# A change to a kernel

A Trainium2 kernel in raw Bass. Each change is traced through the code before it is run; then its result is given, and at the end why.

## The inputs

From the reference program:

~~~python
kernel_name = 'mk_adj_ffn_d4_adj_r2_64be09'
~~~

The reference program's inputs, by name, type and shape:

~~~text
x: float32 [128, 128, 128]
adj: float32 [128, 128, 128]
L0_gnn_W: float32 [128, 128]
L0_gnn_b: float32 [128]
L0_gnn_alpha: float32 []
L0_ffn_Wg: float32 [128, 8]
L0_ffn_bg: float32 [8]
L0_ffn_bias: float32 [8]
L0_ffn_W1: float32 [8, 128, 256]
L0_ffn_b1: float32 [8, 256]
L0_ffn_W2: float32 [8, 256, 128]
L0_ffn_b2: float32 [8, 128]
L1_gnn_W_rel: float32 [128, 128]
L1_gnn_b_rel: float32 [128]
L1_gnn_W_root: float32 [128, 128]
L1_gnn_ln_gamma: float32 [128]
L1_gnn_ln_beta: float32 [128]
L1_ffn_W1: float32 [128, 512]
L1_ffn_b1: float32 [512]
L1_ffn_Wg: float32 [512, 8]
L1_ffn_bg: float32 [8]
L1_ffn_Wd: float32 [8, 512, 128]
L1_ffn_bd: float32 [8, 128]
L2_gnn_gamma: float32 [128]
L2_gnn_beta: float32 [128]
L2_gnn_W_self: float32 [128, 128]
L2_gnn_W_neigh: float32 [128, 128]
L2_ffn_attention_mask: float32 [8, 1, 1, 2048]
L2_ffn_wr: float32 [128, 1]
L2_ffn_br: float32 [1]
L2_ffn_w1: float32 [128, 512]
L2_ffn_b1: float32 [512]
L2_ffn_w2: float32 [512, 128]
L2_ffn_b2: float32 [128]
L3_gnn_W1: float32 [5, 128, 256]
L3_gnn_b1: float32 [5, 256]
L3_gnn_W2: float32 [5, 256, 128]
L3_gnn_b2: float32 [5, 128]
L3_gnn_fusion_w: float32 [5]
L3_ffn_W_gat: float32 [128, 16]
L3_ffn_att_src: float32 [4, 4]
L3_ffn_att_dst: float32 [4, 4]
L3_ffn_b_gat: float32 [16]
L3_ffn_ln_gamma: float32 [16]
L3_ffn_ln_beta: float32 [16]
L3_ffn_W1: float32 [4, 128, 256]
L3_ffn_b1: float32 [4, 256]
L3_ffn_W2: float32 [4, 256, 128]
L3_ffn_b2: float32 [4, 128]
L3_ffn_edge_index: int32 [2, 524288]
~~~

## The kernel

This version passes the check below. Parts that the changes do not touch are left out, as marked.

~~~python
from contextlib import ExitStack
import concourse.bass as bass
import numpy as np
from concourse import mybir
F32, BF16 = mybir.dt.float32, mybir.dt.bfloat16
I32, U32 = mybir.dt.int32, mybir.dt.uint32
ALU, ACT, AX = mybir.AluOpType, mybir.ActivationFunctionType, mybir.AxisListType
P = 128
B, N, D = 128, 128, 128
NODES = B * N
EDGES = 524288
G = 4
NET_TURNS = B // G
NORMS = 10
HIDS, YS = 24, 16
# ... lines 16 to 25 left out
BIG, HUGE = 1e30, 3e38
# ... lines 27 to 48 stand in the diff
        ("L3_ffn_att_src", HE), ("L3_ffn_att_dst", HE), ("L3_ffn_b_gat", HE), ("L3_ffn_ln_gamma", HE),
# ... lines 50 to 61 left out
def build(nc, x_in, adj_in, adjT_in, edges, rows_in_dram, consts_in, expert_biases, mats, out):
# ... lines 63 to 69 stand in the diff
    carry_rows = nc.dram_tensor("carry_rows", (P, 2 * CARRY), F32).ap()
    with ExitStack() as ctx:
        def sb(name, shape, dt=F32, stack=ctx):
            return stack.enter_context(nc.sbuf_tensor(name, shape, dt))
        def bank(name, shape=(P, 512)):
            return ctx.enter_context(nc.psum_tensor(name, list(shape), F32))
        def sem(name):
            return ctx.enter_context(nc.semaphore(name))
        T = bank("T")
# ... lines 79 to 86 stand in the diff
        for name, n in CONSTS:
            const[name] = consts[:, at:at + n]
            at += n
        ident, iota, before, earlier, falling, cut_row = (
# ... lines 91 to 97 left out
        (wt0, wg0, w1_0, w2_0, w_rel, w_root, w1_1, wg1, wd_1, w_self, w_neigh, wr, w1_2, w2_2, w1_3, w2_3, w_gat,
         w1_4, w2_4, b1_0, b1_1, b1_2, b1_3, b1_4) = (mat[name] for name, _ in MATS)
        b2_0 = sb("b2_0", [G * 8, G * D])
# ... lines 101 to 108 stand in the diff
        eps = sb("eps", [P, 1])
        one = sb("one", [P, 1])
# ... lines 111 to 119 stand in the diff
        ZT, NBT, AGT = (sb(n, [P, G * N]) for n in ("ZT", "NBT", "AGT"))
# ... lines 121 to 140 left out
        bits = sb("bits", [P, CHUNK], I32)
        bitsf = bits[:, :].bitcast(F32)
        with ExitStack() as sorting:
            POS_t = sb("POS", [P, TILES], F32, sorting)
            VAL_t = sb("VAL", [P, TILES], F32, sorting)
# ... lines 146 to 163 stand in the diff
        owner_row = sb("owner_row", [P, ROW])
        end_place, end_part = sb("end_place", [P, P], I32), sb("end_part", [P, P], I32)
# ... lines 166 to 182 left out
        denominator = sb("denominator", [P, G, HEADS])
        agg = sb("agg", [P, G, HE])
        tail_gate = sb("tail_gate", [P, G, EXPERTS])
        scattered = [sem(f"scattered{i}") for i in range(4)]
        indices_loaded = [sem(f"indices_loaded{i}") for i in range(2)]
        gathered = [sem(f"gathered{i}") for i in range(2)]
        states_stored = [sem(f"states_stored{i}") for i in range(2)]
        vector_ticks, variance_ready, deviation_ready, vector_steps = (
            sem(n) for n in ("vector_ticks", "variance_ready", "deviation_ready", "vector_steps"))
        outputs_ready, outputs_used, adj_loaded, adj_rows_used = (
            sem(n) for n in ("outputs_ready", "outputs_used", "adj_loaded", "adj_rows_used"))
        degrees_ready, degree_roots_ready, x_loaded, results_stored = (
            sem(n) for n in ("degrees_ready", "degree_roots_ready", "x_loaded", "results_stored"))
# ... lines 196 to 213 left out
        pre_ready, softplus_steps, joint_mixed_ready, joint_mixed_copied = (
            sem(n) for n in ("pre_ready", "softplus_steps", "joint_mixed_ready", "joint_mixed_copied"))
        joint_hidden_ready, joint_hidden_done, joint_values_ready, joint_values_copied = (
            sem(n) for n in ("joint_hidden_ready", "joint_hidden_done", "joint_values_ready", "joint_values_copied"))
        joints_stacked, joints_ready, edges_loaded, loops_made = (
# ... lines 219 to 258 stand in the diff
            link(ins)
            eng.sem_inc(vector_ticks, 1)
# ... lines 261 to 278 left out
        def vector_network(eng, t, slot):
            count = [0]
            def link(ins):
                ins.then_inc(vector_steps, 1)
                count[0] += 1
                eng.wait_ge(vector_steps, t * NET_STEPS + count[0])
# ... lines 285 to 429 left out
            for k, name in enumerate(("L3_ffn_att_src", "L3_ffn_att_dst")):
# ... lines 431 to 434 left out
                    link(ins)
# ... lines 436 to 442 stand in the diff
            def evacuate(k, dst):
                eng.wait_ge(turned, t * 8 + k)
                eng.activation(dst[:, :], T[:, :], ACT.Copy).then_inc(turned_copied, 1)
            def hidden(n, func, bias):
                eng.wait_ge(hidden_ready, t * HIDS + n + 1)
                eng.activation(HT[:, n % 4, :], HP[n % 2][:, :], func, bias=bias).then_inc(hidden_done, 1)
            def gate_columns(k):
                eng.wait_ge(gates_turned, t * 2 + k)
                eng.activation(CT[:, :], T[0:G * 8, 0:P], ACT.Copy).then_inc(gate_columns_ready, 1)
            eng.wait_ge(degrees_ready, t + 1)
# ... lines 453 to 480 stand in the diff
            evacuate(6, NBT)
# ... lines 482 to 485 left out
            eng.wait_ge(softplus_steps, t * 2 + 1)
# ... lines 487 to 496 stand in the diff
            eng.wait_ge(joint_mixed_ready, t + 1)
            eng.activation(UT[:, :], T[:, 0:GROUPS * GJ], ACT.Copy).then_inc(joint_mixed_copied, 1)
# ... lines 499 to 509 left out
        def tensor_network(eng, t, slot):
# ... lines 511 to 517 left out
            def hidden(n, w, src):
                if n >= 2:
                    eng.wait_ge(hidden_done, t * HIDS + n - 1)
                eng.matmul(HP[n % 2][:, :], w, src[:, :], start=True, stop=True).then_inc(hidden_ready, 1)
# ... lines 522 to 645 left out
        def hold(eng, sem, value, ticks):
            eng.wait_ge(sem, value)
            eng.sem_inc(ticks, 1)
# ... lines 649 to 659 left out
        def sync_network(eng, t, more=True):
            if more:
                hold(eng, adj_rows_used, t + 1, sync_ticks)
                load_adj(eng, t + 1)
                hold(eng, x_used, t + 1, sync_ticks)
                load_x(eng, t + 1)
                hold(eng, mixed2_ready, t + 1, sync_ticks)
                load_adjT(eng, t + 1)
            hold(eng, joints_ready, t + 1, sync_ticks)
            for g in range(G):
                eng.dma_start(ZS[g * JOINTS:(g + 1) * JOINTS, :], Z[0:JOINTS, g, :]).then_inc(joints_stacked, 16)
            if more:
                hold(eng, joint_degrees_ready, t + 1, sync_ticks)
                load_blocks(eng, t + 1)
            hold(eng, fused_ready, t + 1, sync_ticks)
            for g in range(G):
                eng.dma_start(FB[:, g, :], F[g * JOINTS:(g + 1) * JOINTS, :]).then_inc(fused_back, 16)
            hold(eng, table_ready, t + 1, sync_ticks)
            eng.dma_start(table[bass.ds(t * G * N, G * N), :].rearrange("(g n) c -> n g c", g=G),
                          TAB[:, :, :]).then_inc(results_stored, 16)
# ... lines 680 to 686 stand in the diff
            link(eng.tensor_copy(VAL.bitcast(I32)[:, 0:LOOPS], loop_ids[:, :]))
            for c in range(0, TILES, CHUNK):
                cs = slice(c, c + CHUNK)
                link(eng.tensor_scalar(bits[:, :], POS.bitcast(I32)[:, cs], 7, None, ALU.logical_shift_right))
                link(eng.tensor_copy(high[:, cs], bits[:, :]))
                link(eng.tensor_scalar(bits[:, :], POS.bitcast(I32)[:, cs], 127, None, ALU.bitwise_and))
# ... lines 693 to 701 stand in the diff
        def vector_count(eng, t):
            for u in range(UNROLL):
                b = u % 2
                eng.wait_ge(pairs_counted, t * UNROLL + max(u - 1, 0) + FREE)
                onehot_of(eng, OH[:, b, :, :], digit, t * (4 * UNROLL) + 4 * u)
                onehot_of(eng, OH2[:, b, :, :], high, t * (4 * UNROLL) + 4 * u).then_inc(pairs_ready, 1)
        def tensor_count(eng, t):
            for u in range(UNROLL):
                b = u % 2
                eng.wait_ge(pairs_ready, t * UNROLL + u + 1)
                for k in range(4):
                    ins = eng.matmul(T[:, 0:P], OH[:, b, :, k], OH2[:, b, :, k], start=False, stop=False,
                                     skip_group_check=True)
                ins.then_inc(pairs_counted, 1)
        def vector_bases(eng, link):
# ... lines 717 to 821 stand in the diff
                link(eng.tensor_tensor(begun[:, :, :], first_place[:, :].unsqueeze(1).broadcast_to([P, OWN, P]), cuts,
# ... lines 823 to 902 left out
        def vector_scan_turn(eng, t, more=True):
            count = [0]
            def link(ins):
                ins.then_inc(scan_steps, 1)
                count[0] += 1
                eng.wait_ge(scan_steps, t * SCAN_STEPS + count[0] + 2)
# ... lines 909 to 919 left out
        def pool_gather(eng, t):
            for h in range(2):
                hold(eng, sources_ready, t * 2 + h + 1, pool_ticks)
                hold(eng, states_ready, t * 2 + h + FREE, pool_ticks)
                for j in range(SPAN):
                    eng.indirect_dma_start(rows_in[:, h, j * ROW:(j + 1) * ROW], None, table,
                                           bass.IndirectOffsetOnAxis(source[:, h, j:j + 1].bitcast(U32), 0),
                                           bounds_check=NODES - 1, oob_is_err=False).then_inc(gathered[h], 16)
        def load_indices(eng, t, h):
            eng.dma_start(indices[:, h, :], order_rows[:, bass.ds((t * 2 + h) * SPAN, SPAN)]).then_inc(indices_loaded[h], 16)
        def sync_scan(eng, t, more=True):
# ... lines 931 to 985 left out
            def link(ins):
                ins.then_inc(tail_steps, 1)
                count[0] += 1
                eng.wait_ge(tail_steps, t * TAIL_STEPS + count[0])
# ... lines 990 to 1080 left out
        def tensor_tail(eng, t):
            def hidden(n):
                if n >= 2:
                    eng.wait_ge(tail_hidden_done, t * 8 + n - 1 + FREE)
                eng.matmul(HP[n % 2][:, :], w1_4[:, n * D:(n + 1) * D], ZT[:, :], start=True, stop=True)\
                    .then_inc(tail_hidden_ready, 1)
# ... lines 1087 to 1114 left out
        def sync_tail(eng, t, more=True):
# ... lines 1116 to 1121 left out
            eng.dma_start(out[bass.ds(t * G, G)].rearrange("g n d -> n g d"), XIN[:, :, :]).then_inc(out_stored, 16)
        def pool_setup(eng):
# ... lines 1124 to 1131 stand in the diff
                .then_inc(edges_loaded, 16)
            eng.dma_start(VAL.bitcast(I32)[:, LOOPS:TILES], edges[0].rearrange("(p c) -> p c", p=P))\
# ... lines 1134 to 1137 left out
            for name, _ in MATS:
                eng.dma_start(mat[name][:, :], mats[name]).then_inc(weights_loaded, 16)
            eng.wait_ge(cleared, 1)
            for tile, bias, n in ((b2_0, 0, 8), (b2_1, 1, 8), (b2_4, 2, EXPERTS)):
                for g in range(G):
                    eng.dma_start(tile[g * n:(g + 1) * n, g * D:(g + 1) * D], expert_biases[bias])\
# ... lines 1144 to 1151 stand in the diff
            eng.memset(b2_0[:, :], 0.0)
# ... lines 1153 to 1161 stand in the diff
            eng.memset(eps[:, :], EPS)
# ... lines 1163 to 1169 stand in the diff
            eng.tensor_scalar(share[:, :], fusion, share_sum[:, 0:1], None, ALU.subtract).then_inc(fusion_shifted, 1)
# ... lines 1171 to 1175 left out
# ... lines 1176 to 1212 stand in the diff
                sync_scan(sp, t)
# ... lines 1214 to 1216 left out
            sp.wait_ge(carry_ready, 1)
            sp.dma_start(carry_rows, carry_out[:, :]).then_inc(carry_stored, 16)
# ... lines 1219 to 1221 left out
            sp.wait_ge(out_stored, NET_TURNS * 16 + FREE)
            sp.wait_ge(results_stored, NET_TURNS * 48 + FREE)
            for h in range(2):
                sp.wait_ge(states_stored[h], SCAN_TURNS * 16 + FREE)
            for done in scattered:
                sp.wait_ge(done, SCATTERS * 256)
# ... lines 1228 to 1238 stand in the diff
                                    bounds_check=NODES - 1, oob_is_err=False).then_inc(owner_row_loaded, 16)
            with pool.Fori(0, SCAN_TURNS) as t:
                pool_gather(pool, t)
            for h in range(2):
                pool.wait_ge(states_stored[h], SCAN_TURNS * 16 + FREE)
            pool.wait_ge(carry_stored, 16)
            with pool.Fori(0, NET_TURNS) as t:
                pool_tail(pool, t)
        @block.scalar
# ... lines 1248 to 1256 stand in the diff
            act.activation(chain[:, 0, :], chain[:, 0, :], ACT.Exp)
            act.activation(chain[:, 2, :], chain[:, 2, :], ACT.Exp).then_inc(chain_exps_ready, 1)
# ... lines 1259 to 1261 left out
        def _(dve):
            chain_count = [0]
            def link(ins):
                ins.then_inc(vector_links, 1)
                chain_count[0] += 1
                dve.wait_ge(vector_links, chain_count[0])
            def first_link(ins, n=[0]):
# ... lines 1269 to 1288 stand in the diff
            with dve.Fori(0, SCAN_TURNS - 1) as t:
# ... lines 1290 to 1295 left out
        def _(pe):
            pe.wait_ge(bf_consts_ready, 1)
# ... lines 1298 to 1300 left out
            pe.matmul(T[:, 0:P], zeros_b[:, :], zeros_b[:, :], start=False, stop=True,
# ... lines 1302 to 1309 stand in the diff
            with pe.Fori(0, NET_TURNS) as t:
                tensor_tail(pe, t)
def kernel(**inputs):
# ... lines 1313 to 1342 left out
    tables = {
        "ident": np.eye(P, dtype=np.float32), "iota": np.tile(np.arange(P, dtype=np.float32), (P, 1)),
        "before": lower.T, "earlier": lower, "falling": np.tile(np.arange(8, 0, -1, dtype=np.float32), (P, 1)),
# ... lines 1346 to 1363 left out
~~~

## The check

Each version is built for the chip and then run in the instruction-level simulator with its race detector on. The run must end, and the outputs must be finite and agree with the reference within bounds. A version can fail by a data race, a semaphore race, a deadlock, NaN or inf, wrong values, a read of memory that it has not written, or a refusal by the build. The simulator fills memory that was never written with NaN and refuses most reads of bytes that still belong to an earlier tile. The race detector takes semaphore waits and drains, with what follows from them, as order. Queue order serves between TensorE's matmuls and transposes, except in the row-tile case below; on another engine it does not order a compute instruction's write after an earlier compute instruction's read, whatever the distance. It also counts as data races, when nothing orders them, two engines on one PSUM bank and 32-partition quadrant, reads included; two matmuls from different row tiles of one tiling mode into one bank and quadrant; and two Pool instructions in which different Q7 cores both read or both write the same 16 partitions, the cores being counted from each operand's start partition. A wait on an engine's compute instruction covers its earlier compute instructions. Most reads of SBUF or PSUM bytes last written under another tensor's name are refused, padding included.

## Change 1, to the kernel above

~~~diff
--- before.py
+++ after.py
@@ -27,22 +27,20 @@
 LOOPS = NODES // P
 TILES = LOOPS + EDGES // P
 PLACES = TILES * P
-BLOCKS = TILES // P
 WIDTH = PLACES // P
 CHUNK = TILES // 4
 UNROLL = 4
 TURNS = TILES // (4 * UNROLL)
 SCATTERS = TILES // 32
-LOOP_BIT = 1 << 21
-EMPTY = 1 << 22
 FAR = 1 << 20
 SPAN = 64
 SCAN_TURNS = WIDTH // (2 * SPAN)
 OWN = 32
+TILES_FREE = 8
 FREE = 1
 SLOTS = 22
 RANK_NETS = TURNS // SLOTS
-NET_STEPS, RANK_STEPS, SCAN_STEPS, TAIL_STEPS = 95, 5, 30, 39
+NET_STEPS, RANK_STEPS, SCAN_STEPS, TAIL_STEPS = 95, 2, 30, 39
 ROWS = [("L0_gnn_b", D), ("L0_gnn_alpha", 1), ("L0_ffn_bg", 8), ("L0_ffn_bias", 8), ("L1_gnn_ln_gamma", D),
         ("L1_gnn_ln_beta", D), ("L1_gnn_b_rel", D), ("L1_ffn_bg", 8), ("L2_gnn_gamma", D), ("L2_gnn_beta", D),
         ("L2_ffn_br", 1), ("L2_ffn_b2", D), ("L3_gnn_b2", GROUPS * D), ("L3_gnn_fusion_w", GROUPS),
@@ -63,7 +61,6 @@
     table = nc.dram_tensor("table", (NODES, ROW), F32).ap()
     x_mid = nc.dram_tensor("x_mid", (NET_TURNS, P, G * D), F32).ap()
     zT_mid = nc.dram_tensor("zT_mid", (NET_TURNS, P, G * D), F32).ap()
-    by_low = nc.dram_tensor("by_low", (PLACES, 1), F32).ap()
     order = nc.dram_tensor("order", (PLACES, 1), I32).ap()
     order_rows = order.rearrange("(p c) o -> p (c o)", p=P)
     state_rows = nc.dram_tensor("state_rows", (P, WIDTH * ROW), F32).ap()
@@ -79,8 +76,8 @@
         HP = [bank(f"HP{i}") for i in range(2)]
         Y = [bank(f"Y{i}", (P, 4, D)) for i in range(2)]
         T4 = T[:, :].rearrange("p (g d) -> p g d", g=4)
-        RP = [bank(f"RP{i}") for i in range(2)]
-        RT = bank("RT", (P, 4, P))
+        KEYS, LOOK, NEXT = bank("KEYS"), bank("LOOK"), bank("NEXT", (P, P))
+        TURNED = LOOK[:, 0:2 * P].bitcast(BF16)
         consts = sb("consts", [P, CONST_TOTAL])
         at = 0
         const = {}
@@ -101,8 +98,7 @@
         b2_1 = sb("b2_1", [G * 8, G * D])
         b2_4 = sb("b2_4", [G * EXPERTS, G * D])
         wr_wide = sb("wr_wide", [P, P])
-        before_b = sb("before_b", [P, P], BF16)
-        ones_b = sb("ones_b", [P, P], BF16)
+        ident_b, ident128_b = sb("ident_b", [P, P], BF16), sb("ident128_b", [P, P], BF16)
         zeros_b = sb("zeros_b", [P, P], BF16)
         ones = sb("ones", [P, P])
         zeros = sb("zeros", [P, P])
@@ -111,9 +107,9 @@
         gate_bias0 = sb("gate_bias0", [P, 8])
         share = sb("share", [P, GROUPS])
         share_sum = sb("share_sum", [P, 1])
-        count, countT = sb("count", [P, P]), sb("countT", [P, P])
+        count = sb("count", [P, P])
         totals = sb("totals", [P, P])
-        base_low, base_high = sb("base_low", [P, P]), sb("base_high", [P, P])
+        base_high = sb("base_high", [P, P])
         first_place, last_place = sb("first_place", [P, P]), sb("last_place", [P, P])
         XIN, A, AT, X, Z, H, XS, NB, R, W, SP = (
             sb(n, [P, G, D]) for n in ("XIN", "A", "AT", "X", "Z", "H", "XS", "NB", "R", "W", "SP"))
@@ -146,18 +142,17 @@
             POS, VAL = POS_t[:, :], VAL_t[:, :]
             digit = sb("digit", [P, TILES], BF16, sorting)
             high = sb("high", [P, TILES], BF16, sorting)
-            bits2 = sb("bits2", [P, CHUNK], I32, sorting)
             loop_ids = sb("loop_ids", [P, LOOPS], I32, sorting)
             OH = sb("OH", [P, 2, P, 4], BF16, sorting)
             OH2 = sb("OH2", [P, 2, P, 4], BF16, sorting)
             iota4 = sb("iota4", [P, P, 4], BF16, sorting)
-            picked = sb("picked", [P, 4, P], F32, sorting)
-            places = sb("places", [P, 4, P], F32, sorting)
-            run = sb("run", [P, 2, P], F32, sorting)
-            place16 = sb("place16", [P, 16], F32, sorting)
-            skip16 = sb("skip16", [P, 16], F32, sorting)
+            OHT = sb("OHT", [P, 4 * P], F32, sorting)
+            picked = sb("picked", [P, 8, P], F32, sorting)
+            next_place = sb("next_place", [P, 2, P], F32, sorting)
+            place16, equal16, skip16, key16 = (sb(n, [P, 16], F32, sorting)
+                                               for n in ("place16", "equal16", "skip16", "key16"))
             stage_place = sb("stage_place", [P, 2, 16], I32, sorting)
-            stage_value = sb("stage_value", [P, 2, 16], F32, sorting)
+            stage_value = sb("stage_value", [P, 2, 16], I32, sorting)
         begun = sb("begun", [P, OWN, P], BF16)
         begun_sum = sb("begun_sum", [P, P])
         owner = sb("owner", [P, 1], I32)
@@ -219,40 +214,39 @@
             sem(n) for n in ("joints_stacked", "joints_ready", "edges_loaded", "loops_made"))
         pairs_counted, pairs_ready, counts_ready, count_copied = (
             sem(n) for n in ("pairs_counted", "pairs_ready", "counts_ready", "count_copied"))
-        sums_ready, count_turned, count_turn_copied, rank_steps = (
-            sem(n) for n in ("sums_ready", "count_turned", "count_turn_copied", "rank_steps"))
-        onehots_ready, prefixes_ready, totals_ready, ranks_taken = (
-            sem(n) for n in ("onehots_ready", "prefixes_ready", "totals_ready", "ranks_taken"))
-        places_ready, staged, blocks_turned_copied, sorted_loaded = (
-            sem(n) for n in ("places_ready", "staged", "blocks_turned_copied", "sorted_loaded"))
-        blocks_turned, begun_ready, owner_ready, owner_written = (
-            sem(n) for n in ("blocks_turned", "begun_ready", "owner_ready", "owner_written"))
-        ends_ready, owner_row_loaded, states_ready, sources_ready = (
-            sem(n) for n in ("ends_ready", "owner_row_loaded", "states_ready", "sources_ready"))
-        exponents_ready, exps_ready, scan_steps, chain_in_ready = (
-            sem(n) for n in ("exponents_ready", "exps_ready", "scan_steps", "chain_in_ready"))
-        chain_turned, chain_exponents_ready, chain_exps_ready, chain_ready = (
-            sem(n) for n in ("chain_turned", "chain_exponents_ready", "chain_exps_ready", "chain_ready"))
-        chain_back, carry_ready, node_rows_used, tail_staged = (
-            sem(n) for n in ("chain_back", "carry_ready", "node_rows_used", "tail_staged"))
-        node_rows_loaded, tail_steps, node_exponents_ready, node_exps_ready = (
-            sem(n) for n in ("node_rows_loaded", "tail_steps", "node_exponents_ready", "node_exps_ready"))
-        agg_variance_ready, agg_deviation_ready, tail_gap_ready, tail_gap_exp_ready = (
-            sem(n) for n in ("agg_variance_ready", "agg_deviation_ready", "tail_gap_ready", "tail_gap_exp_ready"))
-        tail_gate_ready, tail_x_loaded, tail_outputs_ready, tail_outputs_used = (
-            sem(n) for n in ("tail_gate_ready", "tail_x_loaded", "tail_outputs_ready", "tail_outputs_used"))
-        tail_bias_ready, out_stored, out_ready, tail_hidden_ready = (
-            sem(n) for n in ("tail_bias_ready", "out_stored", "out_ready", "tail_hidden_ready"))
-        tail_hidden_done, tail_gates_turned, tail_gate_columns_ready, tail_z_loaded = (
-            sem(n) for n in ("tail_hidden_done", "tail_gates_turned", "tail_gate_columns_ready", "tail_z_loaded"))
-        free, consts_loaded, weights_loaded, cleared = (
-            sem(n) for n in ("free", "consts_loaded", "weights_loaded", "cleared"))
+        sums_ready, places_begun, rank_steps, tile_counted = (
+            sem(n) for n in ("sums_ready", "places_begun", "rank_steps", "tile_counted"))
+        ranks_taken, onehots_ready, keys_ready, equals_taken = (
+            sem(n) for n in ("ranks_taken", "onehots_ready", "keys_ready", "equals_taken"))
+        lookups_ready, places_ready, onehots_turned, turned_onehots_copied = (
+            sem(n) for n in ("lookups_ready", "places_ready", "onehots_turned", "turned_onehots_copied"))
+        next_copied, staged, begun_ready, owner_ready = (
+            sem(n) for n in ("next_copied", "staged", "begun_ready", "owner_ready"))
+        owner_written, ends_ready, owner_row_loaded, states_ready = (
+            sem(n) for n in ("owner_written", "ends_ready", "owner_row_loaded", "states_ready"))
+        sources_ready, exponents_ready, exps_ready, scan_steps = (
+            sem(n) for n in ("sources_ready", "exponents_ready", "exps_ready", "scan_steps"))
+        chain_in_ready, chain_turned, chain_exponents_ready, chain_exps_ready = (
+            sem(n) for n in ("chain_in_ready", "chain_turned", "chain_exponents_ready", "chain_exps_ready"))
+        chain_ready, chain_back, carry_ready, node_rows_used = (
+            sem(n) for n in ("chain_ready", "chain_back", "carry_ready", "node_rows_used"))
+        tail_staged, node_rows_loaded, tail_steps, node_exponents_ready = (
+            sem(n) for n in ("tail_staged", "node_rows_loaded", "tail_steps", "node_exponents_ready"))
+        node_exps_ready, agg_variance_ready, agg_deviation_ready, tail_gap_ready = (
+            sem(n) for n in ("node_exps_ready", "agg_variance_ready", "agg_deviation_ready", "tail_gap_ready"))
+        tail_gap_exp_ready, tail_gate_ready, tail_x_loaded, tail_outputs_ready = (
+            sem(n) for n in ("tail_gap_exp_ready", "tail_gate_ready", "tail_x_loaded", "tail_outputs_ready"))
+        tail_outputs_used, tail_bias_ready, out_stored, out_ready = (
+            sem(n) for n in ("tail_outputs_used", "tail_bias_ready", "out_stored", "out_ready"))
+        tail_hidden_ready, tail_hidden_done, tail_gates_turned, tail_gate_columns_ready = (
+            sem(n) for n in ("tail_hidden_ready", "tail_hidden_done", "tail_gates_turned", "tail_gate_columns_ready"))
+        tail_z_loaded, consts_loaded, weights_loaded, cleared = (
+            sem(n) for n in ("tail_z_loaded", "consts_loaded", "weights_loaded", "cleared"))
         places_blanked, bf_consts_ready, fusion_shifted, fusion_exp_ready = (
             sem(n) for n in ("places_blanked", "bf_consts_ready", "fusion_shifted", "fusion_exp_ready"))
-        weights_ready0, carry_stored, done, vector_links = (
-            sem(n) for n in ("weights_ready0", "carry_stored", "done", "vector_links"))
-        sync_ticks, pool_ticks = (
-            sem(n) for n in ("sync_ticks", "pool_ticks"))
+        weights_ready0, carry_stored, vector_links, sync_ticks = (
+            sem(n) for n in ("weights_ready0", "carry_stored", "vector_links", "sync_ticks"))
+        pool_ticks = sem("pool_ticks")
         def vector_norms(eng, t, src, dst, k, link, last_signal=None):
             for g in range(G):
                 ins = eng.bn_stats(stats[:, g, :], src[:, g, :])
@@ -436,7 +430,7 @@
                 else:
                     ins.then_inc(table_ready, 1)
             assert count[0] == NET_STEPS, count[0]
-        def scalar_network(eng, t):
+        def scalar_network(eng, t, slot):
             def root(k):
                 eng.wait_ge(variance_ready, t * NORMS + k)
                 eng.activation(deviation[:, :], moments[:, :, 1], ACT.Sqrt, bias=eps[:, 0:1]).then_inc(deviation_ready, 1)
@@ -453,28 +447,42 @@
             eng.activation(degree_root[:, :], degree[:, :], ACT.Sqrt).then_inc(degree_roots_ready, 1)
             root(1)
             evacuate(1, ZT)
+            slot()
             root(2)
             evacuate(2, ZT)
-            for n in range(4):
+            for n in range(2):
+                hidden(n, ACT.Relu, b1_0[:, n:n + 1])
+            slot()
+            for n in range(2, 4):
                 hidden(n, ACT.Relu, b1_0[:, n:n + 1])
             eng.wait_ge(gate_gap_ready, t + 1)
             eng.activation(gap_exp[:, :], top[:, 1, :], ACT.Exp).then_inc(gate_exp_ready, 1)
-            for n in range(4, 16):
-                eng.wait_ge(outputs_ready, t * YS + n // 2 - 1)
-                hidden(n, ACT.Relu, b1_0[:, n:n + 1])
+            slot()
+            for e in range(1, 8):
+                if e < 7:
+                    for n in (2 * e + 2, 2 * e + 3):
+                        eng.wait_ge(outputs_ready, t * YS + n // 2 - 1)
+                        hidden(n, ACT.Relu, b1_0[:, n:n + 1])
+                slot()
             gate_columns(1)
             root(3)
             root(4)
             evacuate(3, ZT)
             eng.wait_ge(mixed1_ready, t + 1)
             eng.activation(AGT[:, :], Y[0][:, :, :].rearrange("p g n -> p (g n)"), ACT.Copy).then_inc(mixed1_copied, 1)
+            slot()
             root(5)
             evacuate(4, ZT)
             for n in range(4):
                 hidden(16 + n, ACT.Gelu, b1_1[:, n:n + 1])
+            slot()
             eng.wait_ge(shifted_ready, t + 1)
             eng.activation(probs[:, :, :], logits[:, :, :], ACT.Exp).then_inc(probs_ready, 1)
+            slot()
+            slot()
             gate_columns(2)
+            for e in range(2, 8):
+                slot()
             root(6)
             root(7)
             evacuate(5, ZT)
@@ -487,10 +495,12 @@
             eng.activation(soft, soft, ACT.Exp, scale=-1.0).then_inc(softplus_steps, 1)
             eng.wait_ge(softplus_steps, t * 2 + 2)
             eng.activation(soft, soft, ACT.Ln, bias=one[:, 0:1]).then_inc(softplus_ready, 1)
+            slot()
             root(8)
             evacuate(7, ZT)
             for n in range(4):
                 hidden(20 + n, ACT.Gelu_apprx_tanh, b1_2[:, n:n + 1])
+            slot()
             root(9)
             eng.wait_ge(joint_degrees_ready, t + 1)
             eng.activation(root5[:, :], deg5[:, :], ACT.Sqrt).then_inc(joint_roots_ready, 1)
@@ -680,7 +690,7 @@
             eng.dma_start(x_mid[bass.ds(t, 1)].rearrange("t p c -> p (t c)"),
                           X[:, :, :].rearrange("p g d -> p (g d)")).then_inc(results_stored, 16)
             eng.dma_start(zT_mid[bass.ds(t, 1)].rearrange("t p c -> p (t c)"), ZT[:, :]).then_inc(results_stored, 16)
-        def vector_prepare_low(eng, link):
+        def vector_prepare(eng, link):
             eng.wait_ge(edges_loaded, 32)
             eng.wait_ge(loops_made, 1)
             link(eng.tensor_copy(POS.bitcast(I32)[:, 0:LOOPS], loop_ids[:, :]))
@@ -693,9 +703,9 @@
                 link(eng.tensor_copy(digit[:, cs], bits[:, :]))
                 link(eng.tensor_scalar(bitsf, high[:, cs], 127.5, 128.0, ALU.is_gt, ALU.mult))
                 link(eng.tensor_tensor(digit[:, cs], digit[:, cs], bitsf, ALU.add))
-                link(eng.tensor_scalar(bitsf, VAL.bitcast(I32)[:, cs], float(NODES - 1), None, ALU.min))
-                link(eng.scalar_tensor_tensor(VAL[:, cs], high[:, cs], float(NODES), bitsf, ALU.mult, ALU.add))
-            link(eng.tensor_scalar(VAL[:, 0:LOOPS], VAL[:, 0:LOOPS], float(LOOP_BIT), None, ALU.add))
+            link(eng.tensor_scalar(VAL.bitcast(I32)[:, :], VAL.bitcast(I32)[:, :], NODES - 1, None, ALU.min))
+            link(eng.tensor_scalar(VAL.bitcast(I32)[:, :], VAL.bitcast(I32)[:, :], NODES - 1, None, ALU.bitwise_and))
+            link(eng.tensor_scalar(VAL.bitcast(I32)[:, 0:LOOPS], VAL.bitcast(I32)[:, 0:LOOPS], NODES, None, ALU.add))
         def onehot_of(eng, out, digits, column):
             return eng.tensor_tensor(out, iota4[:, :, :], digits[:, bass.ds(column, 4)].unsqueeze(1).broadcast_to([P, P, 4]),
                                      ALU.is_equal)
@@ -717,105 +727,102 @@
             eng.wait_ge(counts_ready, 1)
             eng.tensor_copy(count[:, :], T[:, 0:P]).then_inc(count_copied, 1)
             eng.wait_ge(sums_ready, 1)
-            for bank, base in ((Y[0], base_low), (Y[1], base_high)):
-                total = bank[:, 0, :]
-                link(eng.tensor_copy(totals[:, :], total))
-                link(eng.tensor_tensor_scan(base[:, :], totals[:, :], zeros[:, :], 0.0, ALU.add, ALU.add))
-                link(eng.tensor_tensor(base[:, :], base[:, :], totals[:, :], ALU.subtract))
+            link(eng.tensor_copy(totals[:, :], Y[1][:, 0, :]))
+            link(eng.tensor_tensor_scan(base_high[:, :], totals[:, :], zeros[:, :], 0.0, ALU.add, ALU.add))
+            link(eng.tensor_tensor(base_high[:, :], base_high[:, :], totals[:, :], ALU.subtract))
             link(eng.tensor_tensor(first_place[:, :], Y[0][:, 1, :], base_high[:, :], ALU.add))
             link(eng.tensor_tensor(last_place[:, :], first_place[:, :], count[:, :], ALU.add))
             link(eng.tensor_scalar(last_place[:, :], last_place[:, :], -1.0, None, ALU.add))
+            eng.tensor_copy(next_place[:, 0, :], first_place[:, :]).then_inc(places_begun, 1)
+            eng.wait_ge(places_begun, 1)
         def tensor_bases(eng):
             eng.wait_ge(count_copied, 1)
-            eng.transpose(T[:, 0:P], count[:, :], ident[:, :]).then_inc(count_turned, 1)
-            eng.wait_ge(count_turn_copied, 1)
-            eng.matmul(Y[0][:, 0, :], ones[:, :], countT[:, :], start=True, stop=True)
             eng.matmul(Y[1][:, 0, :], ones[:, :], count[:, :], start=True, stop=True)
             eng.matmul(Y[0][:, 1, :], before[:, :], count[:, :], start=True, stop=True).then_inc(sums_ready, 1)
-        def vector_rank(eng, t, s):
+            eng.wait_ge(places_begun, 1)
+            eng.matmul(NEXT[:, :], ident[:, :], first_place[:, :], start=True, stop=False, skip_group_check=True)
+        def vector_rank(eng, t):
             q = t * UNROLL
+            here = bass.ds(t * (4 * UNROLL), 4 * UNROLL)
             steps = [0]
             def link(ins):
                 ins.then_inc(rank_steps, 1)
                 steps[0] += 1
                 eng.wait_ge(rank_steps, t * RANK_STEPS + steps[0])
             def build(u):
-                onehot_of(eng, OH[:, u % 2, :, :], digit, (t - s * TURNS) * (4 * UNROLL) + 4 * u)\
-                    .then_inc(onehots_ready, 1)
+                eng.wait_ge(tile_counted, 4 * (q + u) + (TILES_FREE - 4))
+                if u >= 2:
+                    eng.wait_ge(ranks_taken, q + (u - 1 + FREE))
+                onehot_of(eng, OH[:, u % 2, :, :], digit, t * (4 * UNROLL) + 4 * u)
+                onehot_of(eng, OH2[:, u % 2, :, :], high, t * (4 * UNROLL) + 4 * u).then_inc(onehots_ready, 1)
             build(0)
+            eng.tensor_scalar(skip16[:, :], digit[:, here], 127.5, float(FAR), ALU.is_gt, ALU.mult)
+            link(eng.scalar_tensor_tensor(key16[:, :], high[:, here], float(P), digit[:, here], ALU.mult, ALU.add))
             for u in range(UNROLL):
                 if u + 1 < UNROLL:
                     build(u + 1)
-                eng.wait_ge(prefixes_ready, q + u + 1)
-                link(eng.tensor_tensor(places[:, :, :], RP[u % 2][:, :].rearrange("p (k d) -> p k d", k=4),
-                                       run[:, u % 2, :].unsqueeze(1).broadcast_to([P, 4, P]), ALU.add))
+                eng.wait_ge(keys_ready, q + u + 1)
                 for k in range(4):
-                    eng.tensor_tensor_reduce(picked[:, k, :], places[:, k, :], OH[:, u % 2, :, k], 1.0, 0.0, ALU.mult,
-                                             ALU.add, place16[:, 4 * u + k:4 * u + k + 1])
-                eng.wait_ge(totals_ready, q + u + 1)
-                eng.tensor_tensor(run[:, (u + 1) % 2, :], run[:, u % 2, :], RT[:, u % 2, :], ALU.add)\
-                    .then_inc(ranks_taken, 1)
-                eng.wait_ge(ranks_taken, q + u + 1)
-            here = bass.ds((t - s * TURNS) * (4 * UNROLL), 4 * UNROLL)
-            link(eng.tensor_scalar(skip16[:, :], digit[:, here], 127.5, float(FAR), ALU.is_gt, ALU.mult))
+                    ins = eng.scalar_tensor_tensor(picked[:, k, :], KEYS[:, k * P:(k + 1) * P],
+                                                   key16[:, 4 * u + k:4 * u + k + 1], earlier[:, :], ALU.is_equal,
+                                                   ALU.mult, accum_out=equal16[:, 4 * u + k:4 * u + k + 1])
+                ins.then_inc(equals_taken, 1)
+                eng.wait_ge(lookups_ready, q + u + 1)
+                for k in range(4):
+                    ins = eng.tensor_tensor_reduce(picked[:, 4 + k, :], LOOK[:, k * P:(k + 1) * P], OH2[:, u % 2, :, k], 1.0,
+                                                   0.0, ALU.mult, ALU.add, place16[:, 4 * u + k:4 * u + k + 1])
+                ins.then_inc(ranks_taken, 1)
+            eng.wait_ge(ranks_taken, q + (UNROLL + FREE))
+            link(eng.tensor_tensor(place16[:, :], place16[:, :], equal16[:, :], ALU.add))
             eng.tensor_tensor(POS.bitcast(I32)[:, here], place16[:, :], skip16[:, :], ALU.add).then_inc(places_ready, 1)
             assert steps[0] == RANK_STEPS, steps[0]
         def tensor_rank(eng, t):
             q = t * UNROLL
             for u in range(UNROLL):
                 b = u % 2
-                prefix, total = RP[b], RT[:, b, :]
                 eng.wait_ge(onehots_ready, q + u + 1)
-                if u >= 2:
-                    eng.wait_ge(ranks_taken, q + u - 1)
-                eng.matmul(prefix[:, :].rearrange("p (k d) -> p k d", k=4), before_b[:, :],
-                           OH[:, b, :, :].rearrange("p d k -> p k d"), start=True, stop=False)
-                for k in range(3):
-                    later = OH[:, b, :, k].unsqueeze(1).broadcast_to([P, 3 - k, P])
-                    ins = eng.matmul(prefix[:, (k + 1) * P:].rearrange("p (k d) -> p k d", d=P), ones_b[:, :], later,
-                                     start=False, stop=(k == 2))
-                ins.then_inc(prefixes_ready, 1)
-                if u >= 1:
-                    eng.wait_ge(ranks_taken, q + u)
+                eng.wait_ge(equals_taken, q + u + FREE)
                 for k in range(4):
-                    ins = eng.matmul(total, ones_b[:, :], OH[:, b, :, k], start=(k == 0), stop=(k == 3))
-                ins.then_inc(totals_ready, 1)
-        def pool_scatter(eng, t, s, target, dt):
+                    column = bass.ds(t * (4 * UNROLL) + (4 * u + k), 1)
+                    eng.matmul(KEYS[:, k * P:(k + 1) * P], digit[:, column].broadcast_to([P, P]), ident_b[:, :],
+                               start=True, stop=False)
+                    ins = eng.matmul(KEYS[:, k * P:(k + 1) * P], high[:, column].broadcast_to([P, P]), ident128_b[:, :],
+                                     start=False, stop=True)
+                ins.then_inc(keys_ready, 1)
+                eng.wait_ge(ranks_taken, q + u + FREE)
+                for k in range(4):
+                    ins = eng.transpose(TURNED[:, k * P:(k + 1) * P], OH[:, b, :, k], ident_b[:, :])
+                ins.then_inc(onehots_turned, 1)
+                eng.wait_ge(turned_onehots_copied, q + u + 1)
+                for k in range(4):
+                    eng.wait_ge(next_copied, 4 * (q + u) + (k + FREE))
+                    ins = eng.matmul(LOOK[:, k * P:(k + 1) * P], OHT[:, k * P:(k + 1) * P], next_place[:, k % 2, :],
+                                     start=True, stop=True)
+                    if k == 3:
+                        ins.then_inc(lookups_ready, 1)
+                    eng.matmul(NEXT[:, :], OH[:, b, :, k], OH2[:, b, :, k], start=False, stop=False,
+                               skip_group_check=True).then_inc(tile_counted, 1)
+        def scalar_rank(eng, t):
+            q = t * UNROLL
+            for u in range(UNROLL):
+                eng.wait_ge(onehots_turned, q + u + 1)
+                eng.activation(OHT[:, :], TURNED[:, :], ACT.Copy).then_inc(turned_onehots_copied, 1)
+                for k in range(4):
+                    eng.wait_ge(tile_counted, 4 * (q + u) + (k + 1 + TILES_FREE))
+                    eng.activation(next_place[:, (k + 1) % 2, :], NEXT[:, :], ACT.Copy).then_inc(next_copied, 1)
+        def pool_scatter(eng, t):
             for half in range(2):
                 here = bass.ds(t * 32 + 16 * half, 16)
-                hold(eng, places_ready, t * 2 + half + 1 + s * TURNS, pool_ticks)
+                hold(eng, places_ready, t * 2 + half + 1, pool_ticks)
                 if not (isinstance(t, int) and t == 0):
-                    hold(eng, scattered[2 * s + half], t * 256, pool_ticks)
+                    hold(eng, scattered[half], t * 256, pool_ticks)
                 eng.tensor_copy(stage_place[:, half, :], POS.bitcast(I32)[:, here])
-                eng.tensor_copy(stage_value[:, half, :].bitcast(I32), VAL.bitcast(I32)[:, here]).then_inc(staged, 1)
-                hold(eng, staged, t * 2 + half + 1 + s * TURNS, pool_ticks)
+                eng.tensor_copy(stage_value[:, half, :], VAL.bitcast(I32)[:, here]).then_inc(staged, 1)
+                hold(eng, staged, t * 2 + half + 1, pool_ticks)
                 for j in range(16):
-                    eng.indirect_dma_start(target, bass.IndirectOffsetOnAxis(stage_place[:, half, j:j + 1].bitcast(U32), 0),
-                                           stage_value[:, half, j:j + 1].bitcast(dt), None,
-                                           bounds_check=PLACES - 1, oob_is_err=False)\
-                        .then_inc(scattered[2 * s + half], 16)
-        def vector_prepare_high(eng, link):
-            eng.wait_ge(blocks_turned_copied, BLOCKS)
-            for c in range(0, TILES, CHUNK):
-                cs = slice(c, c + CHUNK)
-                link(eng.tensor_copy(bits[:, :], VAL[:, cs]))
-                link(eng.tensor_scalar(bits2[:, :], bits[:, :], 14, 127, ALU.logical_shift_right, ALU.bitwise_and))
-                link(eng.tensor_copy(digit[:, cs], bits2[:, :]))
-                link(eng.tensor_scalar(high[:, cs], VAL[:, cs], EMPTY - 0.5, 128.0, ALU.is_gt, ALU.mult))
-                link(eng.tensor_tensor(digit[:, cs], digit[:, cs], high[:, cs], ALU.add))
-                link(eng.tensor_scalar(bits[:, :], bits[:, :], NODES - 1, None, ALU.bitwise_and))
-                link(eng.tensor_scalar(VAL[:, cs], VAL[:, cs], LOOP_BIT - 0.5, float(NODES), ALU.is_gt, ALU.mult))
-                link(eng.tensor_tensor(VAL.bitcast(I32)[:, cs], VAL[:, cs], bits[:, :], ALU.add))
-        def tensor_turn_blocks(eng):
-            eng.wait_ge(sorted_loaded, 16)
-            for c in range(BLOCKS):
-                if c >= 2:
-                    eng.wait_ge(blocks_turned_copied, c - 1)
-                eng.transpose(RP[c % 2][:, 0:P], POS[:, c * P:(c + 1) * P], ident[:, :]).then_inc(blocks_turned, 1)
-        def scalar_turn_blocks(eng):
-            for c in range(BLOCKS):
-                eng.wait_ge(blocks_turned, c + 1)
-                eng.activation(VAL[:, c * P:(c + 1) * P], RP[c % 2][:, 0:P], ACT.Copy).then_inc(blocks_turned_copied, 1)
+                    eng.indirect_dma_start(order, bass.IndirectOffsetOnAxis(stage_place[:, half, j:j + 1].bitcast(U32), 0),
+                                           stage_value[:, half, j:j + 1], None,
+                                           bounds_check=PLACES - 1, oob_is_err=False).then_inc(scattered[half], 16)
         def vector_owner(eng, link):
             for c in range(0, P, OWN):
                 cuts = cut_row[:, c:c + OWN].unsqueeze(2).broadcast_to([P, OWN, P])
@@ -1124,8 +1131,10 @@
             eng.iota(loop_ids[:, :], [[P, LOOPS]], base=0, channel_multiplier=1).then_inc(loops_made, 1)
         def sync_setup(eng):
             for free in (pairs_counted, results_stored, states_ready, *states_stored, node_rows_used,
-                         tail_outputs_used, tail_hidden_done, out_stored, out_ready):
+                         tail_outputs_used, tail_hidden_done, out_stored, out_ready, next_copied, equals_taken,
+                         ranks_taken):
                 eng.sem_inc(free, FREE)
+            eng.sem_inc(tile_counted, TILES_FREE)
             eng.dma_start(consts[:, :], consts_in).then_inc(consts_loaded, 16)
             eng.dma_start(row_tile[:, :], rows_in_dram.partition_broadcast(P)).then_inc(consts_loaded, 16)
             eng.dma_start(POS.bitcast(I32)[:, LOOPS:TILES], edges[1].rearrange("(p c) -> p c", p=P))\
@@ -1144,8 +1153,6 @@
                         .then_inc(weights_loaded, 16)
             load_blocks(eng, 0)
             for c in range(4):
-                eng.dma_start(by_low.rearrange("(p c) o -> p (c o)", p=P)[:, c * CHUNK:(c + 1) * CHUNK],
-                              bits2[:, :].bitcast(F32)).then_inc(places_blanked, 16)
                 eng.dma_start(order_rows[:, c * CHUNK:(c + 1) * CHUNK], high[:, 0:2 * CHUNK].bitcast(I32))\
                     .then_inc(places_blanked, 16)
         def vector_setup(eng, link):
@@ -1153,9 +1160,7 @@
             eng.memset(b2_1[:, :], 0.0)
             eng.memset(b2_4[:, :], 0.0)
             eng.memset(ABIN[:, :], 0.0)
-            eng.memset(high[:, :], 0.0)
-            eng.memset(bits2[:, :].bitcast(F32), float(EMPTY)).then_inc(cleared, 1)
-            eng.memset(ones_b[:, :], 1.0)
+            eng.memset(high[:, :], 0.0).then_inc(cleared, 1)
             eng.memset(zeros_b[:, :], 0.0)
             eng.memset(ones[:, :], 1.0)
             eng.memset(zeros[:, :], 0.0)
@@ -1163,7 +1168,8 @@
             link(eng.memset(one[:, :], 1.0))
             eng.wait_ge(consts_loaded, 32)
             link(eng.tensor_copy(iota4[:, :, :], iota[:, :].unsqueeze(2).broadcast_to([P, P, 4])))
-            eng.tensor_copy(before_b[:, :], before).then_inc(bf_consts_ready, 1)
+            eng.tensor_copy(ident_b[:, :], ident)
+            eng.tensor_scalar(ident128_b[:, :], ident, float(P), None, ALU.mult).then_inc(bf_consts_ready, 1)
             link(eng.tensor_tensor(gate_bias0[:, :], row("L0_ffn_bg"), row("L0_ffn_bias"), ALU.add))
             fusion = row("L3_gnn_fusion_w")
             link(eng.tensor_reduce(share_sum[:, :], fusion, AX.X, ALU.max))
@@ -1176,37 +1182,25 @@
             eng.wait_ge(weights_loaded, 16 * (len(MATS) + 3 * G))
             eng.tensor_copy(wr_wide[:, :], wr[:, 0:1].broadcast_to([P, P])).then_inc(weights_ready0, 1)
         block = ctx.enter_context(nc.Block())
-        HALF = NET_TURNS // 2
-        PASS2 = NET_TURNS // 2
-        def over_network(eng, body, before_second):
+        def over_network(eng, body, rank):
+            def slots_of(t):
+                taken = [0]
+                def slot():
+                    if taken[0] < SLOTS:
+                        rank(t * SLOTS + taken[0])
+                        taken[0] += 1
+                return slot
             with eng.Fori(0, RANK_NETS) as t:
-                body(t, 0)
-            with eng.Fori(RANK_NETS, PASS2) as t:
-                body(t, None)
-            before_second()
-            with eng.Fori(PASS2, PASS2 + RANK_NETS) as t:
-                body(t, 1)
-            with eng.Fori(PASS2 + RANK_NETS, NET_TURNS - 1) as t:
-                body(t, None)
-            body(NET_TURNS - 1, None)
-        def slots_of(t, s, rank):
-            taken = [0]
-            def slot():
-                if s is not None and taken[0] < SLOTS:
-                    rank((t - s * PASS2) * SLOTS + (taken[0] + s * TURNS))
-                    taken[0] += 1
-            return slot
+                body(t, slots_of(t))
+            with eng.Fori(RANK_NETS, NET_TURNS - 1) as t:
+                body(t, lambda: None)
+            body(NET_TURNS - 1, lambda: None)
         @block.sync
         def _(sp):
-            def load_sorted():
-                for half in range(2):
-                    sp.wait_ge(scattered[half], SCATTERS * 256)
-                sp.dma_start(POS.rearrange("p (c j) -> p c j", j=P),
-                             by_low.rearrange("(c p j) o -> p c (j o)", p=P, j=P)).then_inc(sorted_loaded, 16)
             sync_setup(sp)
-            over_network(sp, lambda t, s: sync_network(sp, t, more=not isinstance(t, int)), load_sorted)
+            over_network(sp, lambda t, slot: sync_network(sp, t, more=not isinstance(t, int)), None)
             for half in range(2):
-                sp.wait_ge(scattered[2 + half], SCATTERS * 256)
+                sp.wait_ge(scattered[half], SCATTERS * 256)
             load_indices(sp, 0, 0)
             load_indices(sp, 0, 1)
             with sp.Fori(0, SCAN_TURNS - 1) as t:
@@ -1228,11 +1222,10 @@
         @block.gpsimd
         def _(pool):
             pool_setup(pool)
-            pool.wait_ge(places_blanked, 128)
-            for s, (target, dt) in enumerate(((by_low, F32), (order, I32))):
-                pool_scatter(pool, 0, s, target, dt)
-                with pool.Fori(1, SCATTERS) as t:
-                    pool_scatter(pool, t, s, target, dt)
+            pool.wait_ge(places_blanked, 64)
+            pool_scatter(pool, 0)
+            with pool.Fori(1, SCATTERS) as t:
+                pool_scatter(pool, t)
             pool.wait_ge(owner_written, 1)
             pool.wait_ge(results_stored, NET_TURNS * 48 + FREE)
             pool.indirect_dma_start(owner_row[:, :], None, table, bass.IndirectOffsetOnAxis(owner[:, :].bitcast(U32), 0),
@@ -1248,9 +1241,7 @@
         def _(act):
             act.wait_ge(fusion_shifted, 1)
             act.activation(share[:, :], share[:, :], ACT.Exp).then_inc(fusion_exp_ready, 1)
-            act.wait_ge(count_turned, 1)
-            act.activation(countT[:, :], T[:, 0:P], ACT.Copy).then_inc(count_turn_copied, 1)
-            over_network(act, lambda t, s: scalar_network(act, t), lambda: scalar_turn_blocks(act))
+            over_network(act, lambda t, slot: scalar_network(act, t, slot), lambda n: scalar_rank(act, n))
             with act.Fori(0, SCAN_TURNS) as t:
                 scalar_scan(act, t)
             act.wait_ge(chain_exponents_ready, 1)
@@ -1269,20 +1260,15 @@
                 ins.then_inc(scan_steps, 1)
                 n[0] += 1
                 dve.wait_ge(scan_steps, n[0])
-            def prepare_second():
-                vector_prepare_high(dve, link)
-                link(dve.tensor_copy(run[:, 0, :], base_high[:, :]))
             vector_setup(dve, link)
-            dve.wait_ge(places_blanked, 128)
-            vector_prepare_low(dve, link)
+            dve.wait_ge(places_blanked, 64)
+            vector_prepare(dve, link)
             with dve.Fori(0, TURNS) as t:
                 vector_count(dve, t)
             vector_bases(dve, link)
-            link(dve.tensor_copy(run[:, 0, :], base_low[:, :]))
-            over_network(dve, lambda t, s: vector_network(dve, t, slots_of(t, s, lambda n: vector_rank(dve, n, s))),
-                         prepare_second)
+            over_network(dve, lambda t, slot: vector_network(dve, t, slot), lambda n: vector_rank(dve, n))
             for half in range(2):
-                dve.wait_ge(scattered[2 + half], SCATTERS * 256)
+                dve.wait_ge(scattered[half], SCATTERS * 256)
             vector_owner(dve, link)
             vector_scan_start(dve, link)
             vector_sources(dve, 0, 0, first_link)
@@ -1302,8 +1288,8 @@
                       skip_group_check=True).then_inc(counts_ready, 1)
             tensor_bases(pe)
             pe.wait_ge(weights_ready0, 1)
-            over_network(pe, lambda t, s: tensor_network(pe, t, slots_of(t, s, lambda n: tensor_rank(pe, n))),
-                         lambda: tensor_turn_blocks(pe))
+            over_network(pe, lambda t, slot: tensor_network(pe, t, slot), lambda n: tensor_rank(pe, n))
+            pe.matmul(NEXT[:, :], zeros_b[:, :], zeros_b[:, :], start=False, stop=True, skip_group_check=True)
             pe.wait_ge(begun_ready, 1)
             pe.matmul(T[:, 0:1], begun_sum[:, :], ones[:, 0:1], start=True, stop=True).then_inc(owner_ready, 1)
             tensor_chain(pe)
~~~

### Trace

1. The diff, hunk by hunk.
 - Constants: `BLOCKS`, `LOOP_BIT` and `EMPTY` go, `TILES_FREE = 8` comes, and `RANK_STEPS` goes from 5 to 2.
 - DRAM: `by_low` goes.
 - PSUM: `RP` (2) and `RT` become `KEYS`, `LOOK`, `NEXT`; `TURNED` is a BF16 view of `LOOK`.
 - SBUF: `ident_b`, `ident128_b`, `OHT`, `next_place`, `equal16`, `key16` come; `before_b`, `ones_b`, `countT`, `base_low`, `bits2`, `places`, `run` go. `picked` doubles.
 - Semaphores: the list from `sums_ready` on is regrouped; several go, and `places_begun`, `tile_counted`, `equals_taken`, `next_copied` and others come.
 - `scalar_network` gets slots.
 - The prepare, bases and rank functions are rewritten for one sorting pass; `scalar_rank` is new.
 - `pool_scatter` loses `s`, `target` and `dt`; it uses `scattered[half]` alone.
 - Setup: presets for three more semaphores and `tile_counted`, four blanking DMAs instead of eight.
 - Block: `over_network` is one pass; the waits after it move from `scattered[2 + half]` to `scattered[half]`; PE closes `NEXT`.

2. Sizes. TILES = 128 + 4096 = 4224, PLACES = 540672, TURNS = 4224/16 = 264, SLOTS = 22, RANK_NETS = 12, SCATTERS = 132. PSUM has T, two HP, two Y, KEYS, LOOK, NEXT: eight tensors, each within a 2 KiB bank, as many as before. SBUF shrinks: `bits2` and `places` together give back more than `OHT` and the larger `picked` take.

3. Do the ACT slots number 22? 1, 1, 1, then 7 in `range(1, 8)`, 1 after `AGT`, 1 after the Gelu block, 2, 6 in `range(2, 8)`, 1, 1: 22. Where DVE and PE place theirs is left out.

4. Is the arithmetic right? `digit[:, column].broadcast_to` against `ident_b` gives KEYS[p, n] = digit[n]; the second matmul adds 128·high[n]. `key16` is the same sum per partition, so equality times `earlier` counts earlier partitions with the same key. A rejected key has high ≥ 128, so it cannot equal a valid one, and `FAR` = 1048576 lies past PLACES. The lookup gives next_place[digit[p], n], from which `OH2` picks high. The four start=True groups in KEYS are closed one by one, so no open group loses its bits.

5. Can NEXT be read by ACT while PE writes it? Tile j's count increments `tile_counted`; copy j waits for j + 1 + 8. Tile j+1 on PE first waits for `next_copied` ≥ j + 2, which with the preset of 1 means copy j is done. First trip: tile 0 waits ≥ 1, preset, and reads `next_place[:, 0]`, ordered by `places_begun`. Tile 4223 waits ≥ 4224. Slot reuse: copy j overwrites what lookup j−1 read, and lookup j−1 precedes count j on PE. PE's closing matmul comes twenty network turns later, behind `hidden_done` waits on later ACT work.

6. LOOK. The transposes wait for `ranks_taken` ≥ q + u + 1, so all earlier DVE reads are done; lookups overwrite TURNED only after `turned_onehots_copied`; DVE reads after `lookups_ready`. The bf16 transposes write unit-step, even-length runs, which the Trainium skill's PSUM page gives as landing at their own addresses. OHT is rewritten only after later transposes, hence after the earlier lookups. KEYS is closed by `equals_taken` and `keys_ready`.

7. OH and OH2 reuse. Group g waits `tile_counted` ≥ 4g + 4: g = 0 waits 4, g = 1 waits 8, both met by the preset; g = 2 waits 12, which is four tiles, group 0. DVE's own reads of OH2 are closed by `ranks_taken` ≥ q + u for u ≥ 2, and by the wait at the turn's end for u = 0 and 1.

8. `skip16` is written after `build(0)` with no wait on the previous turn's last `tensor_tensor`, which reads it. Linked network work between two slots would close that; DVE's slot lines are left out, so this stays a possibility. `place16` is behind the `key16` link.

9. Presets: `tile_counted` gets 8, and `next_copied`, `equals_taken`, `ranks_taken` get 1 each, from SP. The engine increments follow waits that need the preset, so the first threshold has one meeting. Scatter staging: `t * 256` on `scattered[half]` matches 16 DMAs × 16 per turn. Blanking is 4 × 16 = 64, as both waiters now ask.

10. The removed second pass carried increments of `scattered[2]` and `scattered[3]`: the old `.then_inc(scattered[2 * s + half], 16)` with s = 1. Which waits go with them? DVE's and SP's waits after the network were moved to `scattered[half]`. The list is still `scattered = [sem(f"scattered{i}") for i in range(4)]`, in no hunk. SP's tail is also in no hunk: `for done in scattered:` / `sp.wait_ge(done, SCATTERS * 256)`. It lies between the hunk that ends in the `sync_scan` region and the one at old line 1228.

11. By hand: SP reaches the tail after `carry_stored`, `out_stored`, `results_stored` and `states_stored`. `scattered[0]` and `scattered[1]` each stand at 132 × 256 = 33792 and pass. `scattered[2]` is to reach 33792; its value is 0, since the only printed scatter increments name `scattered[half]` with half in 0, 1. The same holds for `scattered[3]`. No preset in `sync_setup` names them. SP waits for ever after all other work is finished.

12. Weighing. The new PSUM traffic closes at `next_copied`, `tile_counted` and `ranks_taken`; the `skip16` reuse is only possible. The wait on two semaphores that nothing printed increments any more holds on every schedule, and the run should not end. The forecast is a hang at SP's final waits.

Verdict before the run: it deadlocks (chance of passing: 4 in 100).

### Result

The version deadlocked.

~~~text
DeadlockException: Deadlock detected!
simulate(): machine quiescent with 5 timeline(s) still parked — deadlock:
  The program has branches, so an instruction said to be still to come may never run.
  Core 0: SP is stuck at I-394 (EventSemaphore): scattered2 (Sem102) is 0 and must be >= 33792. Nothing found on this core adds to it.
  Core 0: ACT is stuck at I-17688 (EventSemaphore): barrier_Pool_Activation_PE_DVE_SP_release (Sem97) is 0 and must be >= 1. PL I-17697 (EventSemaphore) would add 4, but comes 1 instruction after I-17696, where PL is stuck.
  Core 0: PL is stuck at I-17696 (EventSemaphore): barrier_Pool_Activation_PE_DVE_SP_gather (Sem96) is 3 and must be >= 4. SP I-17693 (Drain) would add 1, but comes 2 instructions after I-394, where SP is stuck.
  Core 0: PE is stuck at I-17690 (EventSemaphore): barrier_Pool_Activation_PE_DVE_SP_release (Sem97) is 0 and must be >= 1. PL I-17697 (EventSemaphore) would add 4, but comes 1 instruction after I-17696, where PL is stuck.
  Core 0: DVE is stuck at I-17692 (EventSemaphore): barrier_Pool_Activation_PE_DVE_SP_release (Sem97) is 0 and must be >= 1. PL I-17697 (EventSemaphore) would add 4, but comes 1 instruction after I-17696, where PL is stuck.
~~~

## Trying a fix

Step 10 found this fault and step 11 the count: SP's I-394 is the third pass of `for done in scattered:`, where `scattered2` stays 0 against 132 × 256 = 33792. The four barrier lines only follow. Making the list two long leaves a wait for each semaphore that `pool_scatter` still increments.

~~~diff
--- before.py
+++ after.py
@@ -179,5 +179,5 @@
         agg = sb("agg", [P, G, HE])
         tail_gate = sb("tail_gate", [P, G, EXPERTS])
-        scattered = [sem(f"scattered{i}") for i in range(4)]
+        scattered = [sem(f"scattered{i}") for i in range(2)]
         indices_loaded = [sem(f"indices_loaded{i}") for i in range(2)]
         gathered = [sem(f"gathered{i}") for i in range(2)]
~~~

With two semaphores in the list, SP's last loop asks only for `scattered[0]` and `scattered[1]`, which both reach 33792, as the earlier waits on them have already shown. Every printed index into the list is `half`, 0 or 1. All other engines stood at the closing barrier, so the run should end. What remains is the comparison of outputs and a race that the hang may have hidden. Chance of passing: 88 in 100.

The patched version passed the check.

The pass confirms that the two-entry list ends the hang, and that no other fault, the `skip16` reuse of step 8 included, shows in the check; the patched version was not run on a chip. It cures the fault and gives up nothing of the change. SP's tail loop now repeats waits that SP met before `load_indices`, so it is redundant but harmless.

## Why change 1 failed

The rule, from code and message: a wait for a count that its semaphore's increments cannot reach never ends, and here nothing increments `scattered[2]` or `scattered[3]`. Before the change, the s = 1 pass of `pool_scatter` supplied the increments through `scattered[2 * s + half]`.

A chip would hang too (not run): the Trainium skill's page on debugging hangs lists unsatisfiable semaphore waits as a cause.

The trace in hindsight. The forecast was right. Steps 10 and 11 decided it. SP stops at the first of the two unfed semaphores and never reaches `scattered[3]`.

Step 8 rested on left-out DVE slot lines. The patched version keeps the same `skip16` lines and passed, so the checker met no race there; about a chip that says nothing.

To carry over. When a change removes increments of a semaphore, look for every wait on it, in unchanged lines and in loops over a whole list too, and check that the increments left still reach the count it asks for.
